# A change to a kernel

A Trainium2 kernel in raw Bass. Each change is traced through the code before it is run; then its result is given, and at the end why.

## The inputs

From the reference program:

~~~python
kernel_name = 'mk_flamingo_gated_d2_seqx_r8_79eb75'
~~~

The reference program's inputs, by name, type and shape:

~~~text
x: float32 [16, 128, 256]
ctx_2048: float32 [16, 128, 256]
g_xattn: float32 [2]
g_ffn: float32 [2]
L0_xattn_ssm_kernel: float32 [16, 256]
L0_xattn_D: float32 [16]
L0_ffn_w12: float32 [8, 256, 256]
L0_ffn_w3: float32 [8, 256, 128]
L0_ffn_router_w: float32 [8, 256]
L0_ffn_expert_bias: float32 [8]
L0_ffn_sw1: float32 [1024, 256]
L0_ffn_sw2: float32 [1024, 256]
L0_ffn_sw3: float32 [256, 1024]
L1_ffn_Wr: float32 [32, 256]
L1_ffn_br: float32 [32]
L1_ffn_W1: float32 [32, 128, 256]
L1_ffn_W2: float32 [32, 256, 128]
L1_ffn_Ws1: float32 [256, 256]
L1_ffn_Ws2: float32 [256, 256]
~~~

## The kernel

This version passes the check below. Parts that the changes do not touch are left out, as marked.

~~~python
from contextlib import ExitStack
import concourse.bass as bass
from concourse import mybir
F32 = mybir.dt.float32
F32R = mybir.dt.float32r
BF16 = mybir.dt.bfloat16
ALU = mybir.AluOpType
ACT = mybir.ActivationFunctionType
AX_X = mybir.AxisListType.X
P = 128
NB = 16
D = 256
T = NB * P
NH0, HD0 = 16, 8
NH1, HD1 = 16, 16
E0, E1 = 8, 32
U0 = 1024 // P + E0
U1 = E1 + 256 // P
TOP0, TOP1, G1, KG1 = 2, 6, 8, 4
SCALE1 = HD1 ** -0.5
ROUTE_SCALE = 2.5
BLK = 512
NBLK = T // BLK
BPB = BLK // P
EPS = 1e-5
FILL = -1.0e30
TAKEN = -2.0e30
S = 4
class Steps:
    def __init__(self, sem, start=0):
        self.sem, self.n = sem, start
    def up(self, ins, by=1):
        ins.then_inc(self.sem, by)
        self.n += by
        return self.n
def ap_of(view, offset, dims):
    return bass.AP(view.tensor, view.offset + offset, [list(view.ap[0])] + dims)
def build(nc, x, ctx_rev, ctx_rev_t, ctx_nat, ctx_nat_t, g_x, g_f, kpad, d_skip, wu0, rw0, eb0, wu1, rw1, br1,
          ident_c, anti_c, identb_c, rowmask_c, headmask_c, causal_c, out):
    top = ExitStack()
    with top:
        def sb(name, shape, dt=F32, ctx=top):
            return ctx.enter_context(nc.sbuf_tensor(name, shape, dt))
        def sem(name):
            return top.enter_context(nc.semaphore(name))
        bank = [top.enter_context(nc.psum_tensor(f"bank{i}", [P, 2, 512], F32)) for i in range(4)]
        def bk(i):
            return bank[i // 2][:, i % 2, :]
        X = sb("X", [P, NB, D])
        mv = sb("mv", [P, NB, 2])
        rstd = sb("rstd", [P, NB])
        ident = sb("ident", [P, P])
        tg = sb("tg", [P, 4])
        stats = sb("stats", [P, NB, 6])
        mhalf = sb("mhalf", [P, NB])
        vpe = sb("vpe", [P, NB])
# ... lines 57 to 68 left out
        def variances(dve, done, n, ready):
            for b in range(NB):
                last = dve.bn_aggr(mv[:, b, :], stats[:, b, :])
            last.then_inc(done, 1)
            dve.wait_ge(done, n + 1)
            dve.tensor_scalar(vpe[:], mv[:, :, 1], EPS, None, ALU.add).then_inc(ready, 1)
        def plain(eng):
            eng.sem_inc(s_held, 1)
        def rstd_part(phase):
            return sem(f"var_ready{phase}"), sem(f"rstd_ready{phase}")
        pa = ExitStack()
        with pa:
# ... lines 81 to 125 left out
            with nc.Block() as block:
                @block.sync
                def _(sp):
# ... lines 129 to 136 left out
                    for v in range(4):
                        src = bass.AP(kpad.tensor, kpad.offset + v * 384, [[1, P], [4 * 384, 4], [1, D]])
# ... lines 139 to 148 left out
                def _(pool):
# ... lines 150 to 170 left out
                def _(act):
# ... lines 172 to 190 left out
                    def operands(b, u, landed, has_next=True, values_landed=None):
# ... lines 192 to 206 left out
                        for blk in range(2):
                            dst = ap_of(VP[:, u, blk].rearrange("p a b -> p (a b)"), 0, [[P, 4], [40, 4], [1, 8]])
                            src = cRT[:, 1 - blk, bass.ds(b * P, P)].rearrange("p (g v i) -> p g v i", g=4, v=4)
# ... lines 210 to 235 left out
                def _(pe):
# ... lines 237 to 296 left out
                def _(dve):
                    dve.sem_inc(s_w, 2)
                    dve.sem_inc(s_xd, 2)
                    st = Steps(s_st)
# ... lines 301 to 314 left out
                    def decay(b, u, j):
# ... lines 316 to 320 left out
                        dve.tensor_tensor(W[:, j % 4, :, :], bank[j % 2][:, :, 0:384], TM[:, v, g:g + 2, :],
                                          ALU.mult).then_inc(s_w, 1)
                    def residual(b, u):
                        dve.wait_ge(s_a2, 4 * b + 12)
                        xb = X[:, bass.ds(b, 1), :].rearrange("p a d -> p (a d)")
                        dve.scalar_tensor_tensor(xb, acc_bank(u), tg[:, 0:1], xb, ALU.mult, ALU.add).then_inc(s_xd, 1)
                    def moments(b):
# ... lines 328 to 330 left out
                        dve.bn_stats(stats[:, bass.ds(b, 1), :].rearrange("p a d -> p (a d)"), xb).then_inc(s_sd, 1)
# ... lines 332 to 370 left out
        def feed_forward(tag, E, U, gated, rw, rbias, wu, gates, tgcol, route, final):
            WC = 768 if gated else 512
            HB = 2 if gated else 4
            LA = 1 if gated else 2
            WA = 2 if gated else 1
            YL = 0 if gated else 1
            NU = NBLK * U
            pf = ExitStack()
# ... lines 379 to 497 stand in the diff
                G = sb(f"G{tag}", [P, S, BLK], F32, pf)
                r = sb(f"r{tag}", [P, S, BLK], F32, pf)
                t = sb(f"t{tag}", [P, S, BLK], F32, pf)
                y = sb(f"y{tag}", [P, S, BLK], F32, pf)
                yhi = sb(f"yhi{tag}", [P, S, BLK], F32R, pf)
                ylo = sb(f"ylo{tag}", [P, S, BLK], F32R, pf)
                os_ = sb(f"os{tag}", [P, 2, BLK], F32, pf)
                s_wl = [sem(f"{tag}_w_loaded{i}") for i in range(S)]
                s_gl = [sem(f"{tag}_g_loaded{i}") for i in range(S)]
# ... lines 507 to 513 left out
                s_yl = sem(f"{tag}_y_lo")
                s_od = sem(f"{tag}_unit_out")
                s_os = sem(f"{tag}_out_scaled")
                s_ot = sem(f"{tag}_out_t")
                s_xa = sem(f"{tag}_x_added")
                s_xs = sem(f"{tag}_x_step")
# ... lines 520 to 559 stand in the diff
                                sp.dma_start(out.rearrange("(b p) d -> p b d", p=P)[:, blk * BPB:(blk + 1) * BPB, :],
                                             X[:, blk * BPB:(blk + 1) * BPB, :]).then_inc(s_fin, 16)
                            sp.wait_ge(s_fin, 16 * NBLK)
# ... lines 563 to 568 stand in the diff
                        def w_lo(blk, N, n, slot, landed):
                            pool.wait_ge(s_wh, N + 1)
                            pool.tensor_tensor(wlo[:, slot, :], wraw[:, slot, :], whi[:, slot, :].bitcast(F32),
                                               ALU.subtract).then_inc(s_wo, 1)
                        walk(pool, w_lo if gated else mult)
                    @block.scalar
                    def _(act):
                        def w_hi(N, slot, landed):
                            act.wait_ge(s_wl[slot], landed)
                            act.wait_ge(s_od, N + 1)
                            act.activation(whi[:, slot, :], wraw[:, slot, :], ACT.Copy).then_inc(s_wh, 1)
                        def y_hi(N, slot):
                            act.wait_ge(s_yd, N + S + 1)
                            act.wait_ge(s_od, N + 1)
                            act.activation(yhi[:, slot, :], y[:, slot, :], ACT.Copy).then_inc(s_yh, 1)
                        def hidden(N, slot, hb):
                            act.wait_ge(s_hd, N + 1)
                            act.wait_ge(s_yd, N + 1)
                            if gated:
                                act.activation(r[:, slot, :], bank[hb][:, 0, :], ACT.Silu).then_inc(s_ac, 1)
                            else:
                                act.activation(r[:, slot, :], bk(hb), ACT.Relu).then_inc(s_ac, 1)
                        def unit(blk, N, n, slot, landed):
                            def weights():
                                if not (is_int(N) and N + WA >= NU):
                                    w_hi(N + WA, (slot + WA) % S, landed + 16 * ((slot + WA) // S))
                            if not gated:
                                weights()
                            hidden(N, slot, slot % HB)
                            if gated:
                                weights()
                            if YL == 0:
                                y_hi(N, slot)
                            elif not (is_int(N) and N == 0):
                                y_hi(N - 1, (slot - 1) % S)
                        def epilogue(blk):
                            if YL == 1 and blk == NBLK - 1:
                                y_hi(NU - 1, (NU - 1) % S)
                            act.wait_ge(s_od, S + (blk + 1) * U)
                            if blk > 0:
                                act.wait_ge(s_ot, blk)
# ... lines 610 to 618 stand in the diff
                        dve.sem_inc(s_td, S)
                        dve.sem_inc(s_xa, 2)
                        def w_lo(N, slot):
                            dve.wait_ge(s_wh, N + 1)
                            dve.tensor_tensor(wlo[:, slot, :], wraw[:, slot, :], whi[:, slot, :].bitcast(F32),
                                              ALU.subtract).then_inc(s_wo, 1)
                        def y_lo(N, slot):
                            dve.wait_ge(s_yh, N + 1)
                            dve.tensor_tensor(ylo[:, slot, :], y[:, slot, :], yhi[:, slot, :].bitcast(F32),
                                              ALU.subtract).then_inc(s_yl, 1)
                        def unit(blk, N, n, slot, landed):
# ... lines 630 to 633 left out
                            if gated:
                                dve.tensor_tensor(t[:, slot, :], bank[slot % HB][:, 1, :], r[:, slot, :], ALU.mult).then_inc(s_td, 1)
                                dve.wait_ge(s_gl[slot], landed)
                                dve.wait_ge(s_td, N + S + 1)
                                dve.tensor_tensor(y[:, slot, :], t[:, slot, :], G[:, slot, :], ALU.mult).then_inc(s_yd, 1)
                            else:
                                dve.wait_ge(s_gl[slot], landed)
                                dve.tensor_tensor(t[:, slot, :], r[:, slot, :], G[:, slot, :], ALU.mult).then_inc(s_td, 1)
# ... lines 642 to 645 left out
                        def epilogue(blk):
                            if YL == 1 and blk == NBLK - 1:
                                y_lo(NU - 1, (NU - 1) % S)
                            dve.wait_ge(s_ot, blk + 1)
                            for i in range(2):
                                xv = X[:, blk * BPB + 2 * i:blk * BPB + 2 * i + 2, :].rearrange("p b d -> p (b d)")
                                last = dve.tensor_tensor(xv, acc(blk)[:, i, :], xv, ALU.add)
                            last.then_inc(s_xa, 1)
                            if not final:
# ... lines 655 to 663 stand in the diff
                        def h_prod(blk, N, slot):
                            pe.wait_ge(s_wo, S + N + 1)
                            if gated:
                                pe.wait_ge(s_td, N + S - HB + 1)
                            else:
                                pe.wait_ge(s_ac, N - HB + 1) if not (is_int(N) and N < HB) else None
# ... lines 670 to 677 left out
                                        m += 1
                            last.then_inc(s_hd, 1)
                        def o_prod(blk, N, n, slot):
                            pe.wait_ge(s_yl, N + 1)
                            first = is_int(n) and n == 0
# ... lines 683 to 688 stand in the diff
                                    last = pe.matmul(acc(blk)[:, c, :], w_[:, slot, wc], y_[:, slot, :],
                                                     start=(first and m == 0), stop=(end and m == 2), skip_group_check=True)
                            last.then_inc(s_od, 1)
                        def unit(blk, N, n, slot, landed):
                            if not (is_int(N) and N + LA >= NU):
                                nxt = blk + 1 if is_int(n) and n + LA >= U else blk
                                h_prod(nxt, N + LA, (slot + LA) % S)
                            o_prod(blk, N, n, slot)
                        def epilogue(blk):
                            pe.wait_ge(s_os, blk + 1)
                            for j in range(BPB):
                                for c in range(2):
# ... lines 701 to 785 stand in the diff
                step(dve.tensor_tensor(self.gm[:], self.gr[:, :, 0:G1], self.gd[:, :, 0:G1], ALU.not_equal))
                for k in range(E1 // G1):
                    last = dve.tensor_tensor(self.pd[:, :, 0:E1].rearrange("p b (g k) -> p b g k", k=E1 // G1)[:, :, :, k],
                                             q[:, :, :, k], self.gm[:], ALU.mult)
                step(last)
                top_k(dve, step, self.pd, self.rd, self.m8, E1, TOP1)
                step(dve.tensor_tensor(self.wt[:], self.rd[:, :, 0:E1], self.pd[:, :, 0:E1], ALU.not_equal))
                step(dve.tensor_tensor(self.wt[:], self.wt[:], self.sc[:], ALU.mult))
# ... lines 794 to 801 stand in the diff
            KT = sb("ctx_nat_t_sb", [P, 2, T], ctx=pc)
            headmask = sb("headmask", [P, 8], ctx=pc)
            causal = sb("causal", [P, 4, P], BF16, pc)
            identb = sb("identb", [P, P], BF16, pc)
            KP = sb("k_heads", [P, 2, 2, 8, P], ctx=pc)
            V = sb("v_slot", [P, 2, D + HD1], ctx=pc)
            xn = sb("xn_c", [P, 2, D], ctx=pc)
# ... lines 809 to 817 left out
            s_v, s_r = rstd_part("c")
            s_ag = sem("c_moments")
# ... lines 820 to 824 left out
            s_n = sem("c_normed")
# ... lines 826 to 846 left out
            with nc.Block() as block:
                @block.sync
                def _(sp):
                    sp.dma_start(headmask[:], headmask_c).then_inc(s_cc, 16)
                    sp.dma_start(causal[:], causal_c).then_inc(s_cc, 16)
                    sp.dma_start(identb[:], identb_c).then_inc(s_cc, 16)
                    for i in range(2):
                        ht = slice(T // 2 * i, T // 2 * (i + 1))
                        sp.dma_start(KT[:, :, ht], ctx_nat_t.rearrange("(c p) t -> p c t", p=P)[:, :, ht]).then_inc(s_cl[i], 16)
                    with sp.Fori(0, NB // 2) as i:
                        for u in range(2):
                            sp.wait_ge(s_pv, 8 * i + (4 * u + 4))
                            sp.dma_start(V[:, u, 0:D], ctx_nat[bass.ds(i * 2 * P + u * P, P), :]).then_inc(s_vl[u], 16)
                @block.gpsimd
                def _(pool):
                    pool.memset(V[:, :, D:D + HD1], 0.0).then_inc(s_vz, 1)
                    pool.wait_ge(s_v, 1)
                    pool.tensor_tensor(rstd[:], vpe[:], mhalf[:], ALU.pow).then_inc(s_r, 1)
                    def operands(b, u):
                        pool.wait_ge(s_s, 4 * b + 4)
                        for c in range(2):
                            last = pool.tensor_tensor(KP[:, u, c, :, :], KT[:, c, bass.ds(b * P, P)].unsqueeze(1).broadcast_to((P, 8, P)),
                                                      headmask[:].unsqueeze(2).broadcast_to((P, 8, P)), ALU.mult)
                        last.then_inc(s_kp, 1)
                    pool.wait_ge(s_cc, 48)
                    for i in range(2):
                        pool.wait_ge(s_cl[i], 16)
                        with pool.Fori(0, NB // 4) as j:
                            for u in range(2):
                                operands(8 * i + j * 2 + u, u)
                @block.tensor
                def _(pe):
# ... lines 879 to 952 left out
                def _(act):
# ... lines 954 to 974 left out
                def _(dve):
# ... lines 976 to 981 left out
                    def normed(b, u):
                        dve.wait_ge(s_xt, b + 1)
                        xb = X[:, bass.ds(b, 1), :].rearrange("p a d -> p (a d)")
                        dve.tensor_scalar(xn[:, u, :], xb, mv[:, bass.ds(b, 1), 0:1].rearrange("p a d -> p (a d)"),
                                          rstdq[:, bass.ds(b, 1)], ALU.subtract, ALU.mult).then_inc(s_n, 1)
# ... lines 987 to 1084 left out
~~~

## The check

Each version is built for the chip and then run in the instruction-level simulator with its race detector on. The run must end, and the outputs must be finite and agree with the reference within bounds. A version can fail by a data race, a semaphore race, a deadlock, NaN or inf, wrong values, a read of memory that it has not written, or a refusal by the build. The simulator fills memory that was never written with NaN and refuses most reads of bytes that still belong to an earlier tile.

## Change 1, to the kernel above

~~~diff
--- before.py
+++ after.py
@@ -379,119 +379,34 @@
             with pf:
                 xh = sb(f"xh{tag}", [P, 2, T], F32R, pf)
                 xl = sb(f"xl{tag}", [P, 2, T], F32R, pf)
-                pr = ExitStack()
-                with pr:
-                    xn = sb(f"xn{tag}", [P, BPB, D], F32, pr)
-                    rwf = sb(f"rwf{tag}", [P, 2, E], F32, pr)
-                    rwh = sb(f"rwh{tag}", [P, 2, E], F32R, pr)
-                    rwl = sb(f"rwl{tag}", [P, 2, E], F32R, pr)
-                    bias = sb(f"bias{tag}", [P, E], F32, pr)
-                    lts = sb(f"lts{tag}", [E, BLK], F32, pr)
-                    lg = sb(f"lg{tag}", [P, NB, E], F32, pr)
-                    gt = sb(f"gt{tag}", [P, NB, U], F32, pr)
-                    gts = sb(f"gts{tag}", [U, T], F32, pr)
-                    s_v, s_r = rstd_part(tag)
-                    s_ag = sem(f"{tag}_moments")
-                    s_rl = sem(f"{tag}_router_loaded")
-                    s_rw = sem(f"{tag}_router_split")
-                    s_n = sem(f"{tag}_normed")
-                    s_t = sem(f"{tag}_transposed")
-                    s_h = sem(f"{tag}_hi_ready")
-                    s_l = sem(f"{tag}_lo_ready")
-                    s_lt = sem(f"{tag}_logits_t")
-                    s_lc = sem(f"{tag}_logits_t_copied")
-                    s_lg = sem(f"{tag}_logits")
-                    s_lgc = sem(f"{tag}_logits_copied")
-                    s_sg = sem(f"{tag}_sigmoid")
-                    s_ro = sem(f"{tag}_route_step")
-                    s_gt = sem(f"{tag}_gates_ready")
-                    s_gT = sem(f"{tag}_gates_t")
-                    s_gc = sem(f"{tag}_gates_t_copied")
-                    s_gst = sem(f"{tag}_gates_stored")
-                    rt = route(pr, tag, lg, gt, bias, s_ro, s_sg)
-                    with nc.Block() as block:
-                        @block.sync
-                        def _(sp):
-                            sp.dma_start(rwf[:], rw.rearrange("(c p) e -> p c e", p=P)).then_inc(s_rl, 16)
-                            sp.dma_start(bias[:], rbias.partition_broadcast(P)).then_inc(s_rl, 16)
-                            sp.wait_ge(s_gc, 4)
-                            sp.dma_start(gates, gts[:]).then_inc(s_gst, 16)
-                            sp.wait_ge(s_gst, 16)
-                        @block.gpsimd
-                        def _(pool):
-                            pool.wait_ge(s_v, 1)
-                            pool.tensor_tensor(rstd[:], vpe[:], mhalf[:], ALU.pow).then_inc(s_r, 1)
-                        @block.tensor
-                        def _(pe):
-                            pe.sem_inc(s_t, 1)
-                            pe.wait_ge(s_rw, 4)
-                            with pe.Fori(0, NBLK) as k:
-                                pe.wait_ge(s_n, k + 1)
-                                pe.wait_ge(s_l, k + 1)
-                                for c in range(2):
-                                    for j in range(BPB):
-                                        last = pe.transpose(bk(c)[:, j * P:(j + 1) * P], xn[:, j, c * P:(c + 1) * P], ident[:])
-                                last.then_inc(s_t, 1)
-                                pe.wait_ge(s_h, k + 1)
-                                pe.wait_ge(s_l, k + 2)
-                                m = 0
-                                for c in range(2):
-                                    for w_, x_ in ((rwh, xh), (rwh, xl), (rwl, xh)):
-                                        last = pe.matmul(bk(2)[0:E, :], w_[:, c, :], x_[:, c, bass.ds(k * BLK, BLK)],
-                                                         start=(m == 0), stop=(m == 5))
-                                        m += 1
-                                last.then_inc(s_lt, 1)
-                                pe.wait_ge(s_lc, k + 1)
-                                pe.wait_ge(s_lgc, k + 1)
-                                plain(pe)
-                                for j in range(BPB):
-                                    last = pe.transpose(bk(3)[:, j * E:(j + 1) * E], lts[:, j * P:(j + 1) * P], ident[0:E, 0:E])
-                                last.then_inc(s_lg, 1)
-                            pe.wait_ge(s_gt, 1)
-                            for b in range(NB):
-                                last = pe.transpose(bk(4 + b // 4)[0:U, (b % 4) * P:(b % 4 + 1) * P], gt[:, b, :], ident[:])
-                                if b % 4 == 3:
-                                    last.then_inc(s_gT, 1)
-                        @block.scalar
-                        def _(act):
-                            act.wait_ge(s_rl, 32)
-                            act.activation(rwh[:].rearrange("p c e -> p (c e)"), rwf[:].rearrange("p c e -> p (c e)"), ACT.Copy).then_inc(s_rw, 1)
-                            with act.Fori(0, NBLK) as k:
-                                act.wait_ge(s_t, k + 2)
-                                for c in range(2):
-                                    last = act.activation(xh[:, c, bass.ds(k * BLK, BLK)], bk(c), ACT.Copy)
-                                last.then_inc(s_h, 1)
-                                act.wait_ge(s_lt, k + 1)
-                                act.activation(lts[:], bk(2)[0:E, :], ACT.Copy).then_inc(s_lc, 1)
-                            rt.scalar(act)
-                            for i in range(4):
-                                act.wait_ge(s_gT, i + 1)
-                                act.activation(gts[:, i * BLK:(i + 1) * BLK], bk(4 + i)[0:U, :], ACT.Copy).then_inc(s_gc, 1)
-                        @block.vector
-                        def _(dve):
-                            dve.sem_inc(s_l, 1)
-                            dve.sem_inc(s_lgc, 1)
-                            variances(dve, s_ag, 0, s_v)
-                            dve.wait_ge(s_rw, 1)
-                            dve.tensor_tensor(rwl[:], rwf[:], rwh[:].bitcast(F32), ALU.subtract).then_inc(s_rw, 3)
-                            dve.wait_ge(s_r, 1)
-                            with dve.Fori(0, NBLK) as k:
-                                dve.wait_ge(s_t, k + 1)
-                                for j in range(BPB):
-                                    last = dve.tensor_scalar(xn[:, j, :], X[:, bass.ds(k * BPB + j, 1), :].rearrange("p a d -> p (a d)"),
-                                                             mv[:, bass.ds(k * BPB + j, 1), 0:1].rearrange("p a d -> p (a d)"),
-                                                             rstd[:, bass.ds(k * BPB + j, 1)], ALU.subtract, ALU.mult)
-                                last.then_inc(s_n, 1)
-                                dve.wait_ge(s_h, k + 1)
-                                for c in range(2):
-                                    last = dve.tensor_tensor(xl[:, c, bass.ds(k * BLK, BLK)], bk(c),
-                                                             xh[:, c, bass.ds(k * BLK, BLK)].bitcast(F32), ALU.subtract)
-                                last.then_inc(s_l, 1)
-                                dve.wait_ge(s_lg, k + 1)
-                                dve.tensor_copy(lg[:, bass.ds(k * BPB, BPB), :].rearrange("p b e -> p (b e)"),
-                                                bk(3)[:, 0:BPB * E]).then_inc(s_lgc, 1)
-                            dve.wait_ge(s_lgc, NBLK + 1)
-                            rt.vector(dve, s_gt)
+                xn = sb(f"xn{tag}", [P, 2, BPB, D], F32, pf)
+                rwf = sb(f"rwf{tag}", [P, 2, E], F32, pf)
+                rwh = sb(f"rwh{tag}", [P, 2, E], F32R, pf)
+                rwl = sb(f"rwl{tag}", [P, 2, E], F32R, pf)
+                bias = sb(f"bias{tag}", [P, E], F32, pf)
+                lts = sb(f"lts{tag}", [E, BLK], F32, pf)
+                lg = sb(f"lg{tag}", [P, BPB, E], F32, pf)
+                gt = sb(f"gt{tag}", [P, BPB, U], F32, pf)
+                gts = sb(f"gts{tag}", [U, BLK], F32, pf)
+                s_v, s_r = rstd_part(tag)
+                s_ag = sem(f"{tag}_moments")
+                s_rl = sem(f"{tag}_router_loaded")
+                s_rw = sem(f"{tag}_router_split")
+                s_n = sem(f"{tag}_normed")
+                s_t = sem(f"{tag}_transposed")
+                s_h = sem(f"{tag}_hi_ready")
+                s_l = sem(f"{tag}_lo_ready")
+                s_lt = sem(f"{tag}_logits_t")
+                s_lc = sem(f"{tag}_logits_t_copied")
+                s_lg = sem(f"{tag}_logits")
+                s_lgc = sem(f"{tag}_logits_copied")
+                s_sg = sem(f"{tag}_sigmoid")
+                s_gt = sem(f"{tag}_gates_ready")
+                s_gT = sem(f"{tag}_gates_t")
+                s_gc = sem(f"{tag}_gates_t_copied")
+                s_gst = sem(f"{tag}_gates_stored")
+                s_ro = sem(f"{tag}_route_step")
+                rt = route(pf, lg, gt, bias, s_ro)
                 wraw = sb(f"wraw{tag}", [P, S, WC], F32, pf)
                 whi = sb(f"whi{tag}", [P, S, WC], F32R, pf)
                 wlo = sb(f"wlo{tag}", [P, S, WC], F32R, pf)
@@ -520,40 +435,60 @@
                 s_fin = sem(f"{tag}_stored")
                 def acc(blk):
                     return bank[2 + blk % 2]
+                TAIL = (U // S - 1) * S
+                def prep_banks(m):
+                    pair = bank[(2, 3, 3, 2)[m]]
+                    return pair[:, 0, :], pair[:, 1, :]
                 with nc.Block() as block:
                     def slot_value(blk, n, loop):
                         if loop is None:
                             return 16 * ((blk * U + n) // S + 1)
                         i, u = loop
                         return i * 16 + 16 * ((blk * U + u) // S + 1)
-                    def walk(eng, unit, epilogue=None, after=1):
+                    def walk(eng, unit, between=None):
                         for blk in range(NBLK):
                             base = blk * U
                             groups = U // S - 2
                             for n in range(S):
                                 unit(blk, base + n, n, (base + n) % S, slot_value(blk, n, None))
-                                if n == after and blk > 0 and epilogue:
-                                    epilogue(blk - 1)
+                                if between:
+                                    between(blk, n)
                             with eng.Fori(1, 1 + groups) as i:
                                 for u in range(S):
                                     unit(blk, i * S + (base + u), i * S + u, (base + u) % S, slot_value(blk, None, (i, u)))
-                            for n in range((1 + groups) * S, U):
+                            for n in range(TAIL, U):
                                 unit(blk, base + n, n, (base + n) % S, slot_value(blk, n, None))
-                        if epilogue:
-                            epilogue(NBLK - 1)
+                                if between:
+                                    between(blk, n)
                     def is_int(v):
                         return isinstance(v, int)
                     @block.sync
                     def _(sp):
-                        def unit(blk, N, n, slot, landed):
+                        def weights(N, n, slot):
                             sp.wait_ge(s_wo, N + 1)
                             src = wu[n] if is_int(n) else wu[bass.ds(n, 1), :, :].rearrange("a p c -> (a p) c")
                             sp.dma_start(wraw[:, slot, :], src).then_inc(s_wl[slot], 16)
+                        def store_gates(m):
+                            sp.wait_ge(s_gc, m + 1)
+                            sp.dma_start(gates[:, m * BLK:(m + 1) * BLK], gts[:]).then_inc(s_gst, 16)
+                        def unit(blk, N, n, slot, landed):
+                            if not (blk == 0 and is_int(n) and n < S):
+                                weights(N, n, slot)
+                            if is_int(n) and n == 0:
+                                sp.wait_ge(s_gst, 16 * (blk + 1))
                             sp.wait_ge(s_yd, N + 1)
                             cols = slice(blk * BLK, (blk + 1) * BLK)
                             row = gates[n:n + 1, cols] if is_int(n) else gates[bass.ds(n, 1), cols]
                             sp.dma_start(G[:, slot, :], row.rearrange("a t -> (a t)").partition_broadcast(P)).then_inc(s_gl[slot], 16)
-                        walk(sp, unit)
+                        def between(blk, n):
+                            if n == S - 1 and blk < NBLK - 1:
+                                store_gates(blk + 1)
+                        sp.dma_start(rwf[:], rw.rearrange("(c p) e -> p c e", p=P)).then_inc(s_rl, 16)
+                        sp.dma_start(bias[:], rbias.partition_broadcast(P)).then_inc(s_rl, 16)
+                        for N in range(S):
+                            weights(N, N, N)
+                        store_gates(0)
+                        walk(sp, unit, between)
                         if final:
                             for blk in range(NBLK):
                                 sp.wait_ge(s_xa, blk + 3)
@@ -563,6 +498,8 @@
                     @block.gpsimd
                     def _(pool):
                         pool.sem_inc(s_wo if gated else s_yd, S)
+                        pool.wait_ge(s_v, 1)
+                        pool.tensor_tensor(rstd[:], vpe[:], mhalf[:], ALU.pow).then_inc(s_r, 1)
                         def mult(blk, N, n, slot, landed):
                             pool.wait_ge(s_td, N + S + 1)
                             pool.tensor_tensor(y[:, slot, :], t[:, slot, :], r[:, slot, :], ALU.mult).then_inc(s_yd, 1)
@@ -610,9 +547,53 @@
                             for c in range(2):
                                 last = act.activation(os_[:, c, :], acc(blk)[:, c, :], ACT.Copy, scale=tg[:, tgcol:tgcol + 1])
                             last.then_inc(s_os, 1)
+                        def x_hi(m):
+                            act.wait_ge(s_t, m + 1)
+                            for c in range(2):
+                                last = act.activation(xh[:, c, m * BLK:(m + 1) * BLK], prep_banks(m)[c], ACT.Copy)
+                            last.then_inc(s_h, 1)
+                        def logits_t_copy(m):
+                            act.wait_ge(s_lt, m + 1)
+                            if m > 0:
+                                act.wait_ge(s_lg, m)
+                            act.activation(lts[:], prep_banks(m)[0][0:E, :], ACT.Copy).then_inc(s_lc, 1)
+                        def sigmoid(m):
+                            act.wait_ge(s_lgc, m + 1)
+                            if m > 0:
+                                act.wait_ge(s_gt, m)
+                            act.activation(rt.sc[:], lg[:], ACT.Sigmoid).then_inc(s_sg, 1)
+                        def gates_t_copy(m):
+                            act.wait_ge(s_gT, m + 1)
+                            if m > 0:
+                                act.wait_ge(s_gst, 16 * m)
+                            act.activation(gts[:], prep_banks(m)[0][0:U, :], ACT.Copy).then_inc(s_gc, 1)
+                        def between(blk, n):
+                            if n == 1 and blk > 0:
+                                epilogue(blk - 1)
+                            if n == 2 and blk == 0:
+                                gates_t_copy(1)
+                            if blk + 2 < NBLK:
+                                if n == 3:
+                                    x_hi(blk + 2)
+                                if n == TAIL + 1:
+                                    logits_t_copy(blk + 2)
+                                if n == TAIL + 2:
+                                    sigmoid(blk + 2)
+                            if n == 0 and 0 < blk < NBLK - 1:
+                                gates_t_copy(blk + 1)
+                        act.wait_ge(s_rl, 32)
+                        act.activation(rwh[:].rearrange("p c e -> p (c e)"), rwf[:].rearrange("p c e -> p (c e)"), ACT.Copy).then_inc(s_rw, 1)
+                        x_hi(0)
+                        x_hi(1)
+                        logits_t_copy(0)
                         for N in range(WA):
                             w_hi(N, N, 16)
-                        walk(act, unit, epilogue)
+                        logits_t_copy(1)
+                        sigmoid(0)
+                        gates_t_copy(0)
+                        sigmoid(1)
+                        walk(act, unit, between)
+                        epilogue(NBLK - 1)
                     @block.vector
                     def _(dve):
                         dve.sem_inc(s_yd if gated else s_wo, S)
@@ -655,9 +636,60 @@
                                 dve.wait_ge(s_xa, blk + 3)
                                 for b in range(blk * BPB, (blk + 1) * BPB):
                                     dve.bn_stats(stats[:, b, :], X[:, b, :]).then_inc(s_xs, 1)
+                        def normed(m):
+                            if m > 1:
+                                dve.wait_ge(s_t, m - 1)
+                            for j in range(BPB):
+                                b = m * BPB + j
+                                last = dve.tensor_scalar(xn[:, m % 2, j, :], X[:, b, :], mv[:, b, 0:1], rstd[:, b:b + 1],
+                                                         ALU.subtract, ALU.mult)
+                            last.then_inc(s_n, 1)
+                        def x_lo(m):
+                            dve.wait_ge(s_h, m + 1)
+                            for c in range(2):
+                                tok = slice(m * BLK, (m + 1) * BLK)
+                                last = dve.tensor_tensor(xl[:, c, tok], prep_banks(m)[c], xh[:, c, tok].bitcast(F32), ALU.subtract)
+                            last.then_inc(s_l, 1)
+                        def logits(m):
+                            dve.wait_ge(s_lg, m + 1)
+                            if m > 0:
+                                dve.wait_ge(s_sg, m)
+                            rt.logits(dve, prep_banks(m)[1][:, 0:BPB * E].rearrange("p (b e) -> p b e", e=E), s_lgc)
+                        def gates_of(m):
+                            dve.wait_ge(s_sg, m + 1)
+                            if m > 0:
+                                dve.wait_ge(s_gT, m)
+                            rt.gates(dve, s_gt)
+                        def between(blk, n):
+                            if n == 0 and blk == 0:
+                                gates_of(1)
+                            if n == 2 and blk > 0:
+                                epilogue(blk - 1)
+                            if blk + 2 < NBLK:
+                                if n == 1:
+                                    normed(blk + 2)
+                                if n == 3:
+                                    x_lo(blk + 2)
+                                if n == TAIL + 2:
+                                    logits(blk + 2)
+                                if n == TAIL + 3:
+                                    gates_of(blk + 2)
+                        variances(dve, s_ag, 0, s_v)
+                        rt.constants(dve)
+                        dve.wait_ge(s_rw, 1)
+                        dve.tensor_tensor(rwl[:], rwf[:], rwh[:].bitcast(F32), ALU.subtract).then_inc(s_rw, 1)
+                        dve.wait_ge(s_r, 1)
+                        normed(0)
+                        normed(1)
+                        x_lo(0)
+                        x_lo(1)
                         for N in range(0 if gated else WA):
                             w_lo(N, N)
-                        walk(dve, unit, epilogue, 2)
+                        logits(0)
+                        gates_of(0)
+                        logits(1)
+                        walk(dve, unit, between)
+                        epilogue(NBLK - 1)
                     @block.tensor
                     def _(pe):
                         pe.sem_inc(s_od, S)
@@ -683,6 +715,7 @@
                             end = is_int(n) and n == U - 1
                             if first:
                                 pe.wait_ge(s_xa, blk + 1)
+                                pe.wait_ge(s_gc, (1, 3, 4, 4)[blk])
                             for c in range(2):
                                 wc = slice(WC - D + c * P, WC - D + (c + 1) * P)
                                 for m, (w_, y_) in enumerate(((whi, yhi), (whi, ylo), (wlo, yhi))):
@@ -701,85 +734,132 @@
                                     last = pe.transpose(acc(blk)[:, j // 2, (j % 2) * D + c * P:(j % 2) * D + (c + 1) * P],
                                                         os_[:, c, j * P:(j + 1) * P], ident[:])
                             last.then_inc(s_ot, 1)
+                        def transposed(m):
+                            pe.wait_ge(s_n, m + 1)
+                            if m == 2:
+                                pe.wait_ge(s_gc, 2)
+                            if m == 3:
+                                pe.wait_ge(s_xa, 3)
+                            for c in range(2):
+                                for j in range(BPB):
+                                    last = pe.transpose(prep_banks(m)[c][:, j * P:(j + 1) * P], xn[:, m % 2, j, c * P:(c + 1) * P], ident[:])
+                            last.then_inc(s_t, 1)
+                        def logits_t(m):
+                            pe.wait_ge(s_l, m + 1)
+                            tok = slice(m * BLK, (m + 1) * BLK)
+                            i = 0
+                            for c in range(2):
+                                for w_, x_ in ((rwh, xh), (rwh, xl), (rwl, xh)):
+                                    last = pe.matmul(prep_banks(m)[0][0:E, :], w_[:, c, :], x_[:, c, tok], start=(i == 0), stop=(i == 5))
+                                    i += 1
+                            last.then_inc(s_lt, 1)
+                        def logits(m):
+                            pe.wait_ge(s_lc, m + 1)
+                            for j in range(BPB):
+                                last = pe.transpose(prep_banks(m)[1][:, j * E:(j + 1) * E], lts[:, j * P:(j + 1) * P], ident[0:E, 0:E])
+                            last.then_inc(s_lg, 1)
+                        def gates_t(m):
+                            pe.wait_ge(s_gt, m + 1)
+                            for j in range(BPB):
+                                last = pe.transpose(prep_banks(m)[0][0:U, j * P:(j + 1) * P], gt[:, j, :], ident[:])
+                            last.then_inc(s_gT, 1)
+                        def between(blk, n):
+                            if n == 1 and blk > 0:
+                                epilogue(blk - 1)
+                            if n == 1 and blk == 0:
+                                gates_t(1)
+                            if blk + 2 < NBLK:
+                                if n == 2:
+                                    transposed(blk + 2)
+                                if n == TAIL:
+                                    logits_t(blk + 2)
+                                if n == TAIL + 1:
+                                    logits(blk + 2)
+                                if n == TAIL + 3:
+                                    gates_t(blk + 2)
+                        pe.wait_ge(s_rw, 2)
+                        for m in range(2):
+                            transposed(m)
+                        for m in range(2):
+                            logits_t(m)
+                            logits(m)
                         for N in range(LA):
                             h_prod(0, N, N)
-                        walk(pe, unit, epilogue)
+                        gates_t(0)
+                        walk(pe, unit, between)
+                        epilogue(NBLK - 1)
+        def top_k(dve, step, pd, rd, m8, n, k):
+            for b in range(BPB):
+                last = dve.max(m8[:, b, :], pd[:, b, 0:n])
+            step(last)
+            step(dve.memset(m8[:, :, k:8], FILL))
+            for b in range(BPB):
+                last = dve.match_replace(rd[:, b, :], m8[:, b, :], pd[:, b, :], TAKEN)
+            step(last)
         class Route0:
-            def __init__(self, ctx, tag, lg, gt, bias, s_ro, s_sg):
-                self.lg, self.gt, self.bias, self.s, self.s_sg = lg, gt, bias, s_ro, s_sg
-                self.sc = sb("sc0", [P, NB, E0], F32, ctx)
-                self.pd = sb("pd0", [P, NB, E0 + 6], F32, ctx)
-                self.rd = sb("rd0", [P, NB, E0 + 6], F32, ctx)
-                self.m8 = sb("m80", [P, NB, 8], F32, ctx)
-                self.wt = sb("wt0", [P, NB, E0], F32, ctx)
-                self.sm = sb("sm0", [P, NB], F32, ctx)
-                self.rc = sb("rc0", [P, NB], F32, ctx)
-            def scalar(self, act):
-                act.wait_ge(self.s, 1)
-                act.activation(self.sc[:], self.lg[:], ACT.Sigmoid).then_inc(self.s_sg, 1)
-            def vector(self, dve, s_gt):
-                st = Steps(self.s)
+            def __init__(self, ctx, lg, gt, bias, s_ro):
+                self.lg, self.gt, self.bias, self.st = lg, gt, bias, Steps(s_ro)
+                self.sc = sb("sc0", [P, BPB, E0], F32, ctx)
+                self.pd = sb("pd0", [P, BPB, E0 + 6], F32, ctx)
+                self.rd = sb("rd0", [P, BPB, E0 + 6], F32, ctx)
+                self.m8 = sb("m80", [P, BPB, 8], F32, ctx)
+                self.wt = sb("wt0", [P, BPB, E0], F32, ctx)
+                self.sm = sb("sm0", [P, BPB], F32, ctx)
+                self.rc = sb("rc0", [P, BPB], F32, ctx)
+            def constants(self, dve):
+                self.st.up(dve.memset(self.pd[:], FILL))
+                self.st.up(dve.memset(self.gt[:], 1.0))
+                dve.wait_ge(self.st.sem, self.st.n)
+            def logits(self, dve, src, ready):
+                dve.tensor_copy(self.lg[:], src).then_inc(ready, 1)
+            def gates(self, dve, ready):
                 def step(ins):
-                    dve.wait_ge(self.s, st.up(ins))
-                st.up(dve.memset(self.pd[:], FILL))
-                st.up(dve.memset(self.gt[:], 1.0))
-                dve.wait_ge(self.s, st.n)
-                dve.wait_ge(self.s_sg, 1)
-                step(dve.tensor_tensor(self.pd[:, :, 0:E0], self.sc[:], self.bias[:].unsqueeze(1).broadcast_to((P, NB, E0)), ALU.add))
+                    dve.wait_ge(self.st.sem, self.st.up(ins))
+                step(dve.tensor_tensor(self.pd[:, :, 0:E0], self.sc[:], self.bias[:].unsqueeze(1).broadcast_to((P, BPB, E0)), ALU.add))
                 top_k(dve, step, self.pd, self.rd, self.m8, E0, TOP0)
                 step(dve.tensor_tensor(self.wt[:], self.rd[:, :, 0:E0], self.pd[:, :, 0:E0], ALU.not_equal))
                 step(dve.tensor_tensor(self.wt[:], self.wt[:], self.sc[:], ALU.mult))
                 step(dve.tensor_reduce(self.sm[:], self.wt[:], AX_X, ALU.add))
                 step(dve.tensor_scalar(self.sm[:], self.sm[:], 1e-9, None, ALU.add))
                 step(dve.reciprocal(self.rc[:], self.sm[:]))
-                dve.tensor_tensor(self.gt[:, :, 0:E0], self.wt[:], self.rc[:].unsqueeze(2).broadcast_to((P, NB, E0)),
-                                  ALU.mult).then_inc(s_gt, 1)
-        def top_k(dve, step, pd, rd, m8, n, k):
-            for b in range(NB):
-                last = dve.max(m8[:, b, :], pd[:, b, 0:n])
-            step(last)
-            step(dve.memset(m8[:, :, k:8], FILL))
-            for b in range(NB):
-                last = dve.match_replace(rd[:, b, :], m8[:, b, :], pd[:, b, :], TAKEN)
-            step(last)
+                dve.tensor_tensor(self.gt[:, :, 0:E0], self.wt[:], self.rc[:].unsqueeze(2).broadcast_to((P, BPB, E0)),
+                                  ALU.mult).then_inc(ready, 1)
         class Route1:
-            def __init__(self, ctx, tag, lg, gt, bias, s_ro, s_sg):
-                self.lg, self.gt, self.bias, self.s, self.s_sg = lg, gt, bias, s_ro, s_sg
-                self.sc = sb("sc1", [P, NB, E1], F32, ctx)
-                self.hi = [sb(f"hi1{i}", [P, NB, G1], F32, ctx) for i in range(2)]
-                self.lo = [sb(f"lo1{i}", [P, NB, G1], F32, ctx) for i in range(2)]
-                self.gd = sb("gd1", [P, NB, G1 + 8 - KG1], F32, ctx)
-                self.gr = sb("gr1", [P, NB, G1 + 8 - KG1], F32, ctx)
-                self.gm = sb("gm1", [P, NB, G1], F32, ctx)
-                self.pd = sb("pd1", [P, NB, E1 + 8 - TOP1], F32, ctx)
-                self.rd = sb("rd1", [P, NB, E1 + 8 - TOP1], F32, ctx)
-                self.m8 = sb("m81", [P, NB, 8], F32, ctx)
-                self.wt = sb("wt1", [P, NB, E1], F32, ctx)
-                self.sm = sb("sm1", [P, NB], F32, ctx)
-                self.rc = sb("rc1", [P, NB], F32, ctx)
-            def scalar(self, act):
-                act.wait_ge(self.s, 1)
-                act.activation(self.sc[:], self.lg[:], ACT.Sigmoid).then_inc(self.s_sg, 1)
-            def vector(self, dve, s_gt):
-                st = Steps(self.s)
+            def __init__(self, ctx, lg, gt, bias, s_ro):
+                self.lg, self.gt, self.bias, self.st = lg, gt, bias, Steps(s_ro)
+                self.sc = sb("sc1", [P, BPB, E1], F32, ctx)
+                self.hi = [sb(f"hi1{i}", [P, BPB, G1], F32, ctx) for i in range(2)]
+                self.lo = [sb(f"lo1{i}", [P, BPB, G1], F32, ctx) for i in range(2)]
+                self.gd = sb("gd1", [P, BPB, G1 + 8 - KG1], F32, ctx)
+                self.gr = sb("gr1", [P, BPB, G1 + 8 - KG1], F32, ctx)
+                self.gm = sb("gm1", [P, BPB, G1], F32, ctx)
+                self.pd = sb("pd1", [P, BPB, E1 + 8 - TOP1], F32, ctx)
+                self.rd = sb("rd1", [P, BPB, E1 + 8 - TOP1], F32, ctx)
+                self.m8 = sb("m81", [P, BPB, 8], F32, ctx)
+                self.wt = sb("wt1", [P, BPB, E1], F32, ctx)
+                self.sm = sb("sm1", [P, BPB], F32, ctx)
+                self.rc = sb("rc1", [P, BPB], F32, ctx)
+            def constants(self, dve):
+                self.st.up(dve.memset(self.pd[:], FILL))
+                self.st.up(dve.memset(self.gd[:], FILL))
+                self.st.up(dve.memset(self.gt[:], 1.0))
+                dve.wait_ge(self.st.sem, self.st.n)
+            def logits(self, dve, src, ready):
+                dve.tensor_tensor(self.lg[:], src, self.bias[:].unsqueeze(1).broadcast_to((P, BPB, E1)), ALU.add).then_inc(ready, 1)
+            def gates(self, dve, ready):
+                st = self.st
                 def step(ins):
-                    dve.wait_ge(self.s, st.up(ins))
-                step(dve.tensor_tensor(self.lg[:], self.lg[:], self.bias[:].unsqueeze(1).broadcast_to((P, NB, E1)), ALU.add))
-                st.up(dve.memset(self.pd[:], FILL))
-                st.up(dve.memset(self.gd[:], FILL))
-                st.up(dve.memset(self.gt[:], 1.0))
-                dve.wait_ge(self.s, st.n)
-                dve.wait_ge(self.s_sg, 1)
+                    dve.wait_ge(st.sem, st.up(ins))
                 q = self.sc[:].rearrange("p b (g k) -> p b g k", k=E1 // G1)
                 for i in range(2):
                     a, c = q[:, :, :, 2 * i], q[:, :, :, 2 * i + 1]
                     st.up(dve.tensor_tensor(self.hi[i][:], a, c, ALU.max))
                     st.up(dve.tensor_tensor(self.lo[i][:], a, c, ALU.min))
-                dve.wait_ge(self.s, st.n)
+                dve.wait_ge(st.sem, st.n)
                 for i in range(2):
                     st.up(dve.tensor_tensor(self.lo[i][:], self.lo[i][:], self.hi[i][:], ALU.add))
                 st.up(dve.tensor_tensor(self.gm[:], self.hi[0][:], self.hi[1][:], ALU.add))
-                dve.wait_ge(self.s, st.n)
+                dve.wait_ge(st.sem, st.n)
                 step(dve.tensor_tensor(self.lo[0][:], self.lo[0][:], self.lo[1][:], ALU.max))
                 step(dve.tensor_tensor(self.gd[:, :, 0:G1], self.lo[0][:], self.gm[:], ALU.max))
                 top_k(dve, step, self.gd, self.gr, self.m8, G1, KG1)
@@ -794,8 +874,8 @@
                 step(dve.tensor_reduce(self.sm[:], self.wt[:], AX_X, ALU.add))
                 step(dve.tensor_scalar(self.sm[:], self.sm[:], 1e-20, None, ALU.add))
                 step(dve.reciprocal(self.rc[:], self.sm[:]))
-                step(dve.tensor_tensor(self.wt[:], self.wt[:], self.rc[:].unsqueeze(2).broadcast_to((P, NB, E1)), ALU.mult))
-                dve.tensor_scalar(self.gt[:, :, 0:E1], self.wt[:], ROUTE_SCALE, None, ALU.mult).then_inc(s_gt, 1)
+                step(dve.tensor_tensor(self.wt[:], self.wt[:], self.rc[:].unsqueeze(2).broadcast_to((P, BPB, E1)), ALU.mult))
+                dve.tensor_scalar(self.gt[:, :, 0:E1], self.wt[:], ROUTE_SCALE, None, ALU.mult).then_inc(ready, 1)
         feed_forward("f0", E0, U0, True, rw0, eb0, wu0, gates0, 2, Route0, False)
         pc = ExitStack()
         with pc:
~~~

### Trace

1. Hunks in diff order.
 - Set-up: the router block `pr` goes. `xn` becomes [P,2,BPB,D], `lg`, `gt` and `gts` shrink to one token block, and all live in `pf` beside the weights.
 - Walk: `TAIL`, `prep_banks` (bank pairs 2,3,3,2) and `between(blk, n)` replace the old epilogue hook.
 - Sync: the first S weight loads move ahead of the walk. `store_gates(m)` waits on `s_gc` and stores `gts`. G loads wait on `s_gst`.
 - Pool: `rstd` moves in.
 - Scalar: `x_hi`, `logits_t_copy`, `sigmoid` and `gates_t_copy`, some ahead of the walk and some in `between`.
 - Vector: `normed`, `x_lo`, `logits`, `gates_of`.
 - Tensor: `transposed`, `logits_t`, `logits`, `gates_t`, plus a wait on `s_gc` before the first accumulation of a block.
 - Routes: per-block buffers, with `constants`, `logits` and `gates` methods.

2. Constants for the first call, `feed_forward("f0", E0, U0, True, ...)`: U = 1024//128 + 8 = 16, NBLK = 4, NU = 64, S = 4, HB = 2, LA = 1, WA = 2, YL = 0. `TAIL` = (16//4 − 1)·4 = 12 and groups = 2. So the head is n = 0..3, the loop covers 4..11, and the tail 12..15. For f1, U = 34, groups = 6 and `TAIL` = 28, so the tail is 28..33. Every unit is visited once in both.

3. Does everything fit now that `pr` is not released first? Per partition: X 16 KiB, `xh` and `xl` 32, three weight buffers 36, six unit buffers 48, `os_` 4, `xn` 8, `lts` and `gts` 4, which is 148 KiB with small pieces on top. The Trainium skill's SBUF page gives about 208 KiB usable, so space is not close.

4. Prologue, moments and split. Vector runs `variances`, which raises `s_v`. Pool then writes `rstd` and raises `s_r`. Scalar waits `s_rl` ≥ 32, writes `rwh`, `s_rw` = 1. Vector subtracts, `s_rw` = 2, and PE's `pe.wait_ge(s_rw, 2)` matches the changed increment of 1. `normed(0)` and `normed(1)` use separate halves of `xn`. PE transposes into pairs 2 and 3; scalar's `x_hi` waits `s_t`, vector's `x_lo` waits `s_h`, so readers of one bank are chained.

5. Could PE overwrite bank pair 2 while vector still reads it? `logits_t(0)` begins with `pe.wait_ge(s_l, 1)`, given after `x_lo(0)`. Its logits go to `prep_banks(0)[0]`, scalar copies them, and PE `logits(0)` waits `s_lc` and writes the other bank of the pair. `lts` is reused only after `act.wait_ge(s_lg, m)`. These orders hold.

6. Prologue, routing. Scalar runs `logits_t_copy(0)`, `w_hi(0)`, `w_hi(1)`, `logits_t_copy(1)` (needs `s_lt` = 2; PE reaches it after `logits(0)`, which needs `s_lc` = 1, already given), then `sigmoid(0)` (needs `s_lgc` = 1 from vector's `logits(0)`). Vector's `gates_of(0)` gives `s_gt` = 1. PE has issued `h_prod(0)`, needing `s_wo` ≥ 5, met by pool's `w_lo(0)`, then `gates_t(0)`, and scalar's `gates_t_copy(0)` makes `s_gc` = 1. Vector's `logits(1)` needs `s_sg` = 1, then scalar's `sigmoid(1)` has `s_lgc` = 2 and `s_gt` = 1. No cycle up to here.

7. Sync's stream. It loads weights 0..3 into slots 0..3 (each `s_wl[slot]` = 16; the waits `s_wo` ≥ N+1 up to 4 are met by pool's `sem_inc` of 4). `store_gates(0)` waits `s_gc` ≥ 1, met in step 6. Then units 0..3 skip weights (`blk == 0 and is_int(n) and n < S`) and issue only G loads; `s_yd` starts at 4, so `N + 1` ≤ 4 passes. After unit 3, `between(0, 3)` runs `store_gates(1)`: `sp.wait_ge(s_gc, 2)`. Weights 4 come only afterwards, in the first trip of the Fori.

8. Who raises `s_gc` to 2? Only `gates_t_copy` does: once with m = 0 ahead of the walk, then `if n == 2 and blk == 0: gates_t_copy(1)`. `walk` calls `between` after `unit`, so scalar must first finish unit 2.

9. Does scalar's unit 2 need anything sync has not issued? The gated order is `hidden(N, slot, slot % HB)`, then `weights()`, then `y_hi`. `weights()` calls `w_hi(N + WA, (slot + WA) % S, landed + 16 * ((slot + WA) // S))`.
 - Unit 0: `w_hi(2, 2, 16)`, loaded by the preload.
 - Unit 1: `w_hi(3, 3, 16)`, likewise.
 - Unit 2: landed = 16·(2//4 + 1) = 16, (2+2)//4 = 1, giving `w_hi(4, 0, 32)`, so `act.wait_ge(s_wl[0], 32)`.
 `s_wl[0]` holds 16 from the preload. Its next 16 comes from `weights` for N = 4, which sync issues after `store_gates(1)`.

10. The cycle: scalar in unit 2 waits for `s_wl[0]` ≥ 32; that load stands behind sync's `s_gc` ≥ 2; that increment stands behind scalar's unit 2. The guard `is_int(N) and N + WA >= NU` is 4 ≥ 64, false, so the wait is emitted. Sync's stream is printed in full over these lines, and every weight load is in `weights`. No schedule avoids it, since each queue is in order. The other engines pile up behind: PE's `transposed(2)` waits `s_gc` ≥ 2 and `y_hi(2)` never issues.

11. Would f1 do the same? With WA = 1, unit 2 calls `w_hi(3)`, preloaded, and `w_hi(4)` belongs to unit 3, after `gates_t_copy(1)`. The order fits there; only the gated pass has the longer lookahead.

12. Remaining places. Accumulator gates `(1, 3, 4, 4)[blk]` match the pairs: pair 3 is freed for block 1 at `s_gc` = 3, pair 2 for block 2 at 4. `transposed(3)` waits `s_xa` ≥ 3, meaning `epilogue(0)` is done with pair 2. The parts of vector's unit at 630–633 and 642–645 are left out, and the finding does not use them. `route(pf, lg, gt, bias, s_ro)` matches both new constructors.

13. Weighing: the prologue shows no race or unwritten read, and space is ample. The scalar–sync cycle in block 0 of f0 is certain and comes before any later bank sharing. The forecast is that the run stops there, with instructions waiting on each other.

Verdict before the run: it deadlocks (chance of passing: 3 in 100).

### Result

The version deadlocked.

~~~text
DeadlockException: Deadlock detected!
simulate(): machine quiescent with 19 timeline(s) still parked — deadlock:
  Core 0: ACT waits for SP, SP waits for ACT.
  The program has branches, so an instruction said to be still to come may never run.
  Core 0: ACT is stuck at I-1994 (EventSemaphore, just before kernel.py:516): f0_w_loaded0 (Sem159) is 16 and must be >= 32. SP I-1368 (DMACopy, kernel.py:470) would add 16, but comes 5 instructions after I-1353, where SP is stuck; 10 more instructions would add to it.
  Core 0: SP is stuck at I-1353 (DMACopy, kernel.py
~~~

## Trying a fix

Step 10 found it: in f0, ACT parks on `s_wl[0]` at 16 of 32 in unit 2, and SP must first pass `store_gates(1)`. The message is cut at SP's wait. The store needs a later place; moving scalar's copy instead to n = 1 would strand f1, whose `y_hi(1)` sits in unit 2.

~~~diff
--- before.py
+++ after.py
@@ -482,5 +482,5 @@
                             sp.dma_start(G[:, slot, :], row.rearrange("a t -> (a t)").partition_broadcast(P)).then_inc(s_gl[slot], 16)
                         def between(blk, n):
-                            if n == S - 1 and blk < NBLK - 1:
+                            if n == TAIL and blk < NBLK - 1:
                                 store_gates(blk + 1)
                         sp.dma_start(rwf[:], rw.rearrange("(c p) e -> p c e", p=P)).then_inc(s_rl, 16)
~~~

Weights 4 to 11 no longer stand behind `s_gc` ≥ 2. At n = 12 or 28, sync has waited for products that put scalar past `gates_t_copy(1)`. The store still precedes the next block's G loads, and `gates_t_copy(2)`, which waits `s_gst` ≥ 32, comes after unit 0 of block 1. Later blocks recount the same way. The remaining risk is a race or miscount in prep work that the early stop hid, partly in left-out vector lines. Chance of passing: 84 in 100.

The patched version deadlocked.

~~~text
DeadlockException: Deadlock detected!
simulate(): machine quiescent with 43 timeline(s) still parked — deadlock:
  core 0 I-5953: parked on SemWait { wait: SyncWait { sync_type: semaphore, id: 221, ant_name: Some("f1_gates_t_copied"), wait_mode: sem_ge_imm, wait_value: Some(1), wait_reg: None }, receive_overhead_ns: 0 }
  core 0 I-6433: parked on SemWait { wait: SyncWait { sync_type: semaphore, id: 236, ant_name: Some("f1_t_done"), wait_mode: sem_ge_imm, wait_value: Some(5), wait_reg: None }, receive_overhead_ns: 35 }
  core 0 I-6435: parked on DeviceAcquire { device: Engine { engine: Pool, component: WAIT_STAGE }, role: OTHER, parts: DeviceParts { mask: 65535, mode: 0 } }
  core 0 I-6437: parked on DeviceAcquire { device: Engine { engine: Pool, component: WAIT_STAGE }, role: OTHER, parts: DeviceParts { mask: 65535, mode: 0 } }
[cut]
~~~

### A second try, on top of the first

The first fault is gone: the waits now belong to f1, so the store in its new place carried all of f0, and a second cycle shows that it hid. The printed part of the message has `f1_gates_t_copied` below 1 and `f1_t_done` below 5, meaning `gates_t_copy(0)` never ran and vector never finished unit 0; the rest is cut. In f1, LA = 2 and WA = 1. PE issues `h_prod(0, 1, 1)` before `gates_t(0)`, and it waits `s_wo` ≥ S + 1 + 1 = 6. Two preset-beyond counts need `w_lo(1)`, hence `w_hi(1)`, which scalar issues in unit 0, behind `gates_t_copy(0)` and its `s_gT` ≥ 1. Vector's own `w_lo(1)` likely lies in its unit 0. The change's order of `gates_t(0)` after the LA loop set it off. It must precede `h_prod(0, 1, 1)`; ahead of the loop serves both passes.

~~~diff
--- before.py
+++ after.py
@@ -784,7 +784,7 @@
                             logits_t(m)
                             logits(m)
+                        gates_t(0)
                         for N in range(LA):
                             h_prod(0, N, N)
-                        gates_t(0)
                         walk(pe, unit, between)
                         epilogue(NBLK - 1)
~~~

`gates_t(0)` needs only `s_gt` ≥ 1, and that chain runs through `sigmoid(0)` and `logits(0)`, none of which needs a hidden product. Scalar then reaches unit 0 and gives `w_hi(1)`. Bank pair 2 has no other user yet. Recounting f1 with LA = 2 through the tail hooks at 28 to 31 and the start of block 1 finds no further cycle. The residual risk is vector's left-out unit lines, and a race late in f1. Chance of passing: 86 in 100.

The patched version passed the check.

The run confirms both reorderings together. The first hunk alone deadlocked in f1; the second was not run without the first, and the patched version was not run on a chip. It cures the cycles. It gives up the early store of `gts` in blocks 0 to 2 and any overlap of the first `h_prod` with the routing of token block 0; `sigmoid(1)` may still overlap it.

"Weights 4 to 11" falls short: unit `TAIL` loads before `between`, so 4 to 12 in f0 and 4 to 28 in f1. "Bank pair 2 has no other user yet" is false: `transposed(0)`, `logits_t(0)` and `logits(0)` used it, and their reads end before `s_gt`. "It must precede" is too strong: issuing `w_hi(1)` beside `w_hi(0)`, ahead of `sigmoid(0)`, and `w_lo(1)` beside `w_lo(0)` ahead of vector's walk, would break the cycle too. The second try guessed where `w_lo(1)` stands, in lines left out; the cycle does not rest on that, since `w_lo(1)` waits `s_wh` ≥ 2, which needs `w_hi(1)`.

## Why change 1 failed

An in-order queue issues nothing that stands behind its blocked wait. If the increment that the wait needs depends on such an instruction, directly or through another engine, it never comes. The rule comes from the code and the messages. It decides both faults: a prefetch queued behind the gate store in f0, and a gate transpose queued behind a lookahead product in f1.

Before the change, routing had a `Block` of its own that finished ahead of the walk, so neither queue mixed the two. A chip would hang too, as these waits are real semaphores.

The trace in hindsight. The forecast of a deadlock was right, by the right cause: steps 7 to 10 decided it.

Step 10, "PE's `transposed(2)` waits `s_gc` ≥ 2", is false as PE's stopping place: `between(0, 2)` follows unit 2, whose `o_prod` waits `s_yl` ≥ 3 and so depends on the missing `y_hi(2)`; `transposed(2)` is not reached.

Step 11, "The order fits there", holds for the sync cycle but misses f1's own deadlock: `s_wo` starts at 4, `w_lo(0)` makes it 5, and `h_prod(0, 1, 1)` needs 6 before `gates_t(0)`. Step 6 checked that prologue only with `LA` = 1.

The first result settled the f0 cycle alone. The first try's run brought out the one in f1, and the patched version passed with both orders changed.

To carry over. When a wait is inserted into a queue that also issues prefetches or lookahead products, check it against the consumer's lookahead (`WA`, `LA`) in each parameter set: the consumer must reach the awaited increment without a load or product queued behind that wait, and the instruction that gives the increment must not stand behind a lookahead product that needs something queued behind that wait.
